# A change to a kernel

A Trainium2 kernel in raw Bass. Each change is traced through the code before it is run; then its result is given, and at the end why.

## The inputs

The reference program's inputs, by name, type and shape:

~~~text
x: float32 [4, 512, 256]
ctx_1024: float32 [4, 512, 256]
g_xattn: float32 [1]
g_ffn: float32 [1]
L0_xattn_Wq: float32 [256, 256]
L0_xattn_bq: float32 [256]
L0_xattn_Wk: float32 [256, 256]
L0_xattn_bk: float32 [256]
L0_xattn_Wv: float32 [256, 256]
L0_xattn_bv: float32 [256]
L0_xattn_Wo: float32 [256, 256]
L0_xattn_bo: float32 [256]
L0_ffn_w_router: float32 [256, 8]
L0_ffn_fc1_w: float32 [8, 256, 512]
L0_ffn_fc2_w: float32 [8, 256, 256]
L0_ffn_gate_w: float32 [256, 512]
L0_ffn_up_w: float32 [256, 512]
L0_ffn_down_w: float32 [512, 256]
~~~

## The kernel

This version passes the check below. Parts that the changes do not touch are left out, as marked.

~~~python
from contextlib import ExitStack
import concourse.bass as bass
from concourse import mybir
P = 128
ALU = mybir.AluOpType
ACT = mybir.ActivationFunctionType
AX = mybir.AxisListType
F32 = mybir.dt.float32
F32R = mybir.dt.float32r
U32 = mybir.dt.uint32
I32 = mybir.dt.int32
def flamingo_layer(nc, x, ctxT, g_xattn, g_ffn, WqT, bq, WkT, bk, WvT, bv, WoT, bo,
                   w_router, fc1_w, fc2_w, gate_w, up_w, down_w, out):
    B, S, D = x.shape
    H = 16
    DK = D // H
    T = B * S
    NT = T // P
    TB = S // P
    DC = D // P
# ... lines 21 to 25 left out
    G = 4
# ... lines 27 to 33 left out
    KS = TERMS * DK
    KM = KS + 2
    VW = 2 * DK
    VS = DK + 1
# ... lines 38 to 50 left out
    q_scr = nc.dram_tensor("q_parts", (B, 2, D, S), F32, kind="Internal").ap()
    k_scr = nc.dram_tensor("k_parts", (B, 2, D, S), F32, kind="Internal").ap()
    TURNED = GROUPS - 2
    r_scr = nc.dram_tensor("o_scales", (TURNED, G, S), F32, kind="Internal").ap()
# ... lines 55 to 60 left out
    with ExitStack() as stack:
        def sb(name, shape, dt=F32):
            return stack.enter_context(nc.sbuf_tensor(name, shape, dt))
        def sem(name):
            return stack.enter_context(nc.semaphore(name))
        def sems(name, n):
            return [sem(f"{name}{i}") for i in range(n)]
        ident = sb("ident", [P, P])
        before = sb("before", [P, P])
        ones = sb("ones", [P, P])
        W = {n: sb(f"w_{n}", [P, DC, D]) for n in "qkvo"}
# ... lines 72 to 86 left out
        CH = sb("CH", [P, NT, DT])
        ZERO = sb("ZERO", [P, DT])
        stats = sb("stats", [P, NT, 6])
        mv = sb("mv", [P, NT, 2])
        var_eps = sb("var_eps", [P, NT])
        rstd = sb("rstd", [P, NT])
        minus_half = sb("minus_half", [P, NT])
        with nc.sbuf_tensor("QK", [P, 8192], F32R) as QK:
            pass
        R1 = sb("R1", [P, 8192])
        R2 = sb("R2", [P, 8192])
        R3 = sb("R3", [P, 8192])
        R4 = sb("R4", [P, NT * VROW + 1024])
        PS = stack.enter_context(nc.psum_tensor("PS", [P, 8, 512], F32))
        fc1 = R3[:, :].rearrange("p (c e n) -> p c e n", c=DC, e=E)
        XN = R2[:, 0:2048].rearrange("p (s t d) -> p s t d", s=2, t=TB)
        XNT = R2[:, 2048:4096].rearrange("p (s c n) -> p s c n", s=2, c=DC)
        CT = R2[:, 4096:6144].rearrange("p (s c n) -> p s c n", s=2, c=DC)
        QP = R3[:, 4096:8192].rearrange("p (j a n) -> p j a n", j=4, a=2)
        QS = [QK[:, 1024 * g:1024 * (g + 1)].rearrange("p (h n) -> p h n", h=2) for g in range(NG)]
        KST = [QK[:, 4096 + 1024 * g:4096 + 1024 * (g + 1)].rearrange("p (h n) -> p h n", h=2) for g in range(NG)]
        PT = R2[:, :].rearrange("p (k h n) -> p k h n", k=TB, h=G)
        VA = R4[:, 0:NT * VROW].rearrange("p (t w) -> p t w", t=NT)
        PART = [R3[:, 2560 + 512 * n:2560 + 512 * (n + 1)] for n in range(TB - 1)]
        OT = [R4[:, NT * VROW + 512 * i:NT * VROW + 512 * (i + 1)] for i in range(2)]
        nmax = sb("nmax", [P, 2, G * TB])
        nmax_parts = sb("nmax_parts", [P, 2, 2, G * TB])
        mturned = sb("mturned", [P, 2, 2 * G * TB])
        mparts = sb("mparts", [2 * G * TB, 2, P])
# ... lines 116 to 122 stand in the diff
        H2T = R1[:, 0:4096].rearrange("p (c n) -> p c n", c=DC)
        SG = R2[:, 4096:5120].rearrange("p (s n) -> p s n", s=2)
        HS = R1[:, 4096:8192].rearrange("p (s c n) -> p s c n", s=2, c=IC)
        XG = R4[:, 3072:3072 + UN * DT].rearrange("p (s d) -> p s d", s=UN)
        XGT = R4[:, 768:1536].rearrange("p (s d) -> p s d", s=UN)
        HE = R4[:, 1536:2304].rearrange("p (s d) -> p s d", s=UN)
        HET = R4[:, 2304:3072].rearrange("p (s d) -> p s d", s=UN)
        SE = R2[:, 5120:5888].rearrange("p (s d) -> p s d", s=UN)
        YE = R2[:, 5888:6656].rearrange("p (s d) -> p s d", s=UN)
        FU1 = R2[:, 0:4096].rearrange("p (g c n) -> p g c n", g=UP, c=DC)
        FU2 = R1[:, 4096:6144].rearrange("p (g c n) -> p g c n", g=UP, c=IE // P)
        GA = R3[:, :].rearrange("p (t k d) -> p t k d", t=NT, k=2)
        LG = sb("LG", [P, NT, E])
        mx8 = sb("mx8", [P, NT, 8])
        ix8 = sb("ix8", [P, NT, 8], U32)
        ixf = sb("ixf", [P, NT, 2])
        io8 = sb("io8", [P, E])
        io16 = sb("io16", [P, NT])
        io40 = sb("io40", [P, WHOLE])
        unit_at = sb("unit_at", [P, MIXED])
        unit_io = sb("unit_io", [1, 2, UP * MIXED])
        io4 = sb("io4", [P, UP])
        ecap = sb("ecap", [P, E])
        OH = sb("OH", [P, NT, 2, E])
        OHS = sb("OHS", [P, NT, E])
        PRE = sb("PRE", [P, NT + 1, E])
        RK = sb("RK", [P, TB, E])
        PM = sb("PM", [P, NT, 2, E])
        posf = sb("posf", [P, NT, 2])
# ... lines 152 to 168 left out
        eid = sb("eid", [1, WHOLE], I32)
        row = sb("row", [1, WHOLE], I32)
        unit_eid = sb("unit_eid", [1, UP * MIXED], I32)
        unit_row = sb("unit_row", [1, UP * MIXED], I32)
        pad = sb("pad", [1, E], I32)
        sc = sb("sc", [P, 4, NT])
        scg = sb("scg", [P, 2, NT])
        w_in = {n: sem(f"w_in_{n}") for n in ("q", "k", "v", "o", "router", "shared", "fc1", "fc2", "bias", "small")}
        x_in = sems("x_in", B)
        ct_in = sems("ct_in", 2)
        const_ready, consts, units_io = sem("const_ready"), sem("consts"), sem("units_io")
        fu1_dve, fu1_act, fu2_dve, fu2_act = (sem(n) for n in ("fu1_dve", "fu1_act", "fu2_dve", "fu2_act"))
        scaled = sem("scaled")
        ln_stats, ln_mv, ln_ve, ln_rstd = sem("ln_stats"), sem("ln_mv"), sem("ln_ve"), sem("ln_rstd")
        xn_ready, xt_done, xnt_ready = sem("xn_ready"), sem("xt_done"), sem("xnt_ready")
        qk_done, v_done = sem("qk_done"), sem("v_done")
        wq_scaled = sem("wq_scaled")
        high_ready, low_ready, full_ready = sem("high_ready"), sem("low_ready"), sem("full_ready")
        qp_out = sems("qp_out", 4)
        va_ready = sem("va_ready")
        bv_ready, bvo_done, bo_scaled = sem("bv_ready"), sem("bvo_done"), sem("bo_scaled")
        va_ones = sem("va_ones")
        ld_group = sems("ld_group", NG)
        kones = sem("kones")
        smax_done, max_ready = sems("smax_done", 2), sem("max_ready")
        high_max, split_ready, turned_max, m_ready = sem("high_max"), sem("split_ready"), sem("turned_max"), sem("m_ready")
        m_in = sems("m_in", 2)
        summed = sem("summed")
        st_done, exp_done, pv_done, sums_out = sems("st_done", 2), sem("exp_done"), sem("pv_done"), sem("sums_out")
        ot_t, rden_ready, ctx_ready = sem("ot_t"), sem("rden_ready"), sem("ctx_ready")
        ctx_in = sems("ctx_in", 2)
        den_in, scale_out = sems("den_in", 2), sems("scale_out", 2)
        scale_ready, scale_in, ctx_scaled = sem("scale_ready"), sems("scale_in", 2), sem("ctx_scaled")
        ct_t, wo_done, x1_ready = (sem(n) for n in ("ct_t", "wo_done", "x1_ready"))
        ctt_ready, h2t_ready = sems("ctt_ready", DC), sems("h2t_ready", DC)
        wr_zero, lt_done, lt_ready = sem("wr_zero"), sem("lt_done"), sem("lt_ready")
        tg_bo_ready, x_biased = sem("tg_bo_ready"), sem("x_biased")
        h2_ready, h2_t, lg_done, lg_ready = (sem(n) for n in ("h2_ready", "h2_t", "lg_done", "lg_ready"))
        dve_route, chosen, ranked, placed = sem("dve_route"), sem("chosen"), sem("ranked"), sem("placed")
        counted, table_ready, gap_ready, exp_sc = sem("counted"), sem("table_ready"), sem("gap_ready"), sem("exp_sc")
        tokens_in, token_of, dest_ready, combined = (sem(n) for n in ("tokens_in", "token_of", "dest_ready", "combined"))
        zero_ready, zero_out, padded, scattered = sem("zero_ready"), sem("zero_out"), sem("padded"), sem("scattered")
        gu_done, silu_ready, hs_ready, down_done, base_ready = (sem(n) for n in ("gu_done", "silu_ready", "hs_ready", "down_done", "base_ready"))
        xg_in = sems("xg_in", UN)
        xg_t, xgt_ready, h1_done, se_ready, he_ready, he1 = (sem(n) for n in ("xg_t", "xgt_ready", "h1_done", "se_ready", "he_ready", "he1"))
        he_t, het_ready, y_done, y_ready = (sem(n) for n in ("he_t", "het_ready", "y_done", "y_ready"))
        y_out = sems("y_out", UN)
        ga_in = sems("ga_in", B)
        tile_ready, out_done = sem("tile_ready"), sem("out_done")
        block = stack.enter_context(nc.Block())
        def wait(eng, s, n):
            if not isinstance(n, int) or n > 0:
                eng.wait_ge(s, n)
        def mixed(j):
            return j in MIXED_AT
        def rows_in(j):
            return sum(16 * UP if mixed(i) else 16 for i in range(j % UN, j + 1, UN))
        def table_column(j):
            return WHOLE + MIXED_AT.index(j) if mixed(j) else WHOLE_AT.index(j)
        def units(m):
            return range(UP * m, UP * (m + 1))
        STEPS = GROUPS * TB
        EARLY = 7 * G
        EARLY_J = ((0, 0, 0, 0), (0, 0, 0, 0), (2, 2, 4, 4), (4, 4, 4, 4))
        def max_tile(n):
# ... lines 234 to 250 left out
        def ring_bank(*name):
            return (TURN_OF[name] + 2) % 4
# ... lines 253 to 287 left out
        def ctt(b, c):
            n = DC * b + c
            return CTX[:, n, :] if n < TURNED // 2 else CTT
        def times(i):
            return 16 * (i // 2 + 1)
        def pack_heads(queue, i, heads, done):
            for j in heads:
                at = G * DK * (i % 2) + DK * j
                queue.dma_start(CTX[at:at + DK, i // 2, :], OT[i % 2][P // G * j:P // G * j + DK, :]).then_inc(done[i % 2], 16)
        @block.sync
        def _(sp):
            sp.dma_start(CT[:, 0, :, :], ctxT[:, 0:S].rearrange("(c p) n -> p c n", p=P)).then_inc(ct_in[0], 16)
            sp.dma_start(W["k"][:, :, :], WkT.rearrange("(c p) n -> p c n", p=P)).then_inc(w_in["k"], 16)
            sp.dma_start(W["q"][:, :, :], WqT.rearrange("(c p) n -> p c n", p=P)).then_inc(w_in["q"], 16)
            sp.dma_start(CT[:, 1, :, :], ctxT[:, S:2 * S].rearrange("(c p) n -> p c n", p=P)).then_inc(ct_in[1], 16)
# ... lines 303 to 310 left out
            sp.dma_start(W["o"][:, :, :], WoT.rearrange("(c p) n -> p c n", p=P)).then_inc(w_in["o"], 16)
# ... lines 312 to 320 left out
            def load_group(i, pieces=range(UNIT)):
                b, g = divmod(i, NG)
                if i >= NG:
                    for r in range(2):
                        sp.wait_ge(st_done[r], G // 2 * TB * (i - NG + 1))
                else:
                    sp.wait_ge(kones, g + 1)
                rows = slice(g * G * DK, (g + 1) * G * DK)
                for piece in pieces:
                    t, r = divmod(piece, 2)
                    at = slice(HALF * r + t * DK, HALF * r + (t + 1) * DK)
                    sp.dma_start(QS[g][at, :, :].bitcast(F32),
                                 q_scr[b, Q_PART[t], rows, :].rearrange("(h r d) n -> r d h n", r=2, d=DK)[r])\
                      .then_inc(ld_group[g], 16)
                    sp.dma_start(KST[g][at, :, :].bitcast(F32),
                                 k_scr[b, K_PART[t], rows, :].rearrange("(h r d) n -> r d h n", r=2, d=DK)[r])\
                      .then_inc(ld_group[g], 16)
            def load_max(i):
                sp.wait_ge(m_ready, TB * (i + 1))
                for part in range(2):
                    sp.dma_start(QS[i % NG][KS + part:P:HALF, :, :].bitcast(F32).rearrange("p h n -> p (h n)"),
                                 mparts[G * TB * part:G * TB * (part + 1), i % 2, :]).then_inc(m_in[i % 2], 16)
            def load_sums(i):
                sp.wait_ge(summed, (TB - 1) * (i + 1))
                sp.dma_start(DENS[:, i % 2, :], OT[i % 2][DK:P:P // G, :].rearrange("j (q n) -> j q n", n=G * TB)).then_inc(den_in[i % 2], 16)
            def store_scale(i):
                sp.wait_ge(scale_ready, i + 1)
                sp.dma_start(r_scr[i].rearrange("j (q n) -> (j q) n", n=G * TB), SCALE[:, i % 2, :]).then_inc(scale_out[i % 2], 16)
            def load_scale(i):
# ... lines 350 to 357 stand in the diff
                for c in range(DC):
                    sp.dma_start(fc1[:, c, e, :], fc1_w[e, c * P:(c + 1) * P, :].rearrange("e p n -> p e n"))\
                      .then_inc(w_in["fc1"], 16)
                for c in range(IE // P):
                    sp.dma_start(fc2[:, c, e, :], fc2_w[e, c * P:(c + 1) * P, :].rearrange("e p n -> p e n"))\
                      .then_inc(w_in["fc2"], 16)
            EXPERTS_AT = {GROUPS - NG: (0,), GROUPS - 2: (1, 2)}
            store_parts(0)
            parts_stored(0)
            load_group(0)
            store_parts(1)
            load_group(1)
            store_parts(2)
            load_group(2, range(0, 4))
            load_max(0)
            load_group(2, range(4, UNIT))
            load_group(3)
            store_parts(3)
            for i in range(GROUPS):
                if i and (i + 3) % NG == 0 and i + 3 < GROUPS:
                    parts_stored((i + 3) // NG)
                if 0 < i and i + 3 < GROUPS:
                    load_group(i + 3, (0, 1))
                    sp.wait_ge(exp_done, G * (TB * i + 1))
                    load_group(i + 3, range(2, UNIT))
                if i + 1 < GROUPS:
                    load_max(i + 1)
                if 0 <= i - 1 < TURNED:
                    load_sums(i - 1)
                if 0 <= i - 2 < TURNED:
# ... lines 388 to 399 left out
                if i == GROUPS - 1:
                    sp.wait_ge(zero_ready, 3)
                    sp.dma_start(slot_x[E * CAP:ROWS, :].rearrange("(n p) d -> p n d", p=P),
                                 ZERO[:, :].unsqueeze(1).to_broadcast([P, SPARE, DT])).then_inc(zero_out, 16)
# ... lines 404 to 448 left out
            for b in range(B):
                sp.dma_start(GA[:, b * TB:(b + 1) * TB, :, :].rearrange("p t k d -> p t (k d)"),
                             token_y[2 * b * S:2 * (b + 1) * S, :].rearrange("(t p k) d -> p t (k d)", p=P, k=2))\
# ... lines 452 to 462 left out
        def _(pool):
# ... lines 464 to 507 left out
                nc.gpsimd.tensor_tensor(nmax_parts[:, i % 2, 1, :], nmax[:, i % 2, :], nmax_parts[:, i % 2, 0, :],
                                        ALU.subtract).then_inc(split_ready, 1)
            def max_rows(i):
                pool.wait_ge(turned_max, i + 1)
                if i >= 2:
                    pool.wait_ge(summed, (TB - 1) * (i - 1))
                    pool.wait_ge(m_in[i % 2], 32 * (i // 2))
                for k in range(TB):
                    at = slice(32 * k, 32 * (k + 1))
                    nc.gpsimd.tensor_copy(mparts[:, i % 2, at], mturned[at, i % 2, :]).then_inc(m_ready, 1)
                pool.wait_ge(m_ready, TB * (i + 1))
            pool.wait_ge(kones, NG)
            pool.wait_ge(w_in["small"], 64)
            for c in range(DC):
                nc.gpsimd.tensor_scalar(bv_wide[:, c, :], ones[:, :], bv_col[:, c:c + 1], None, ALU.mult).then_inc(bv_ready, 1)
            pool.wait_ge(bv_ready, DC)
            pool.wait_ge(scaled, 3)
            nc.gpsimd.tensor_scalar(tg_bo[:, :], bo_row[:, :], tg[:, 0:1], None, ALU.mult).then_inc(bo_scaled, 1)
            pool.wait_ge(bo_scaled, 1)
            def rest_of_parts(b, j):
                pool.wait_ge(full_ready, 4 * (b - 2) + j + 1)
                pool.wait_ge(low_ready, 4 * b + j)
                nc.gpsimd.tensor_tensor(QP[:, j, 1, :], QP[:, j, 1, :], QP[:, j, 0, :], ALU.subtract).then_inc(low_ready, 1)
            def rstd_second(b):
                pool.wait_ge(ln_ve, B + b + 1)
                sl = slice(b * TB, (b + 1) * TB)
                nc.gpsimd.tensor_tensor(rstd[:, sl], var_eps[:, sl], minus_half[:, sl], ALU.pow).then_inc(ln_rstd, 1)
                pool.wait_ge(wo_done, 2 * (b + 1))
                nc.gpsimd.iota(CH[:, sl, D], [[2 * P, TB]], base=2 * P * TB * b, channel_multiplier=2,
                               allow_small_or_imprecise_dtypes=True).then_inc(tokens_in, 1)
            def scale_context(n):
# ... lines 539 to 545 stand in the diff
                for t in (b * TB + n for n in tiles):
                    for k in range(2):
                        nc.gpsimd.indirect_dma_start(slot_x, bass.IndirectOffsetOnAxis(ap=pos[:, t, k:k + 1], axis=0),
                                                     CH[:, t, :], None).then_inc(scattered, 16)
            nc.gpsimd.memset(taken[:, E:E + 1], 0.0).then_inc(units_io, 1)
            nc.gpsimd.iota(io4[:, :], [[UR, UP]], base=0, channel_multiplier=0,
                           allow_small_or_imprecise_dtypes=True).then_inc(units_io, 1)
            for g in range(UP):
                pool.wait_ge(units_io, 2 + g)
                nc.gpsimd.iota(unit_at[UR * g:UR * (g + 1), :], [[UP, MIXED]], base=g, channel_multiplier=0,
                               allow_small_or_imprecise_dtypes=True).then_inc(units_io, 1)
            pool.wait_ge(units_io, 2 + UP)
            nc.gpsimd.iota(unit_io[:, 0, :], [[1, UP * MIXED]], base=0, channel_multiplier=0,
                           allow_small_or_imprecise_dtypes=True).then_inc(units_io, 1)
            nc.gpsimd.iota(unit_io[:, 1, :], [[UR, UP * MIXED]], base=0, channel_multiplier=0,
                           allow_small_or_imprecise_dtypes=True).then_inc(units_io, 1)
            pool.wait_ge(units_io, 4 + UP)
            for b in (2, 3):
                for j in range(4):
                    if b == 3 and j == 1:
                        split_max(0)
                        pool.wait_ge(low_ready, 4 * b + j)
                        max_rows(0)
                    rest_of_parts(b, j)
            pool.wait_ge(xn_ready, NT)
            pool.wait_ge(tg_bo_ready, 1)
            def bias_x(tiles):
                for t in tiles:
                    nc.gpsimd.tensor_tensor(X[:, t, :], X[:, t, :], tg_bo[:, :], ALU.add).then_inc(x_biased, 1)
            def pack_out(i):
                pool.wait_ge(summed, (TB - 1) * (i + 1))
                pack_heads(pool, i, (0, 1, 2, 3), ctx_in)
            def add_part(i, kt):
                pool.wait_ge(sums_out, TB * i + kt + 1)
                pool.wait_ge(summed, (TB - 1) * i + kt - 1)
                nc.gpsimd.tensor_tensor(OT[i % 2], OT[i % 2], PART[kt - 1], ALU.add).then_inc(summed, 1)
            for i in range(TURNED + 1):
                if i:
                    add_part(i - 1, 3)
                split_max(i + 1)
                max_rows(i + 1)
                if i:
# ... lines 588 to 598 stand in the diff
            scale_context(TURNED // 2 - 2)
            add_part(TURNED, 2)
            add_part(TURNED, 3)
            rstd_second(1)
            scale_context(TURNED // 2 - 1)
            add_part(TURNED + 1, 1)
            add_part(TURNED + 1, 2)
            add_part(TURNED + 1, 3)
            scatter(0, (0,))
            rstd_second(2)
            scatter(0, (1, 2, 3))
            scatter(1, (0, 1))
            rstd_second(3)
            scatter(1, (2, 3))
            for b in range(2, B):
                scatter(b)
            for j in range(SLOTS):
                pool.wait_ge(dest_ready, j + 1)
                pool.wait_ge(y_ready, j + 1)
                nc.gpsimd.indirect_dma_start(token_y, bass.IndirectOffsetOnAxis(ap=dest[:, j:j + 1], axis=0),
                                             YE[:, j % UN, :], None).then_inc(y_out[j % UN], 16)
        @block.scalar
        def _(act):
            act.dma_start(W["v"][:, :, :], WvT.rearrange("(c p) n -> p c n", p=P)).then_inc(w_in["v"], 16)
            act.dma_start(X[:, 0:TB, :], x[0].rearrange("(t p) d -> p t d", p=P)).then_inc(x_in[0], 16)
            for t_, src in ((bias_qk[:, 0, :], bq), (bias_qk[:, 1, :], bk)):
                act.dma_start(t_, src).then_inc(w_in["bias"], 16)
            def v_copy(b, at_bank, h):
                act.wait_ge(v_done, 2 * b + h + 1)
                at = slice(b * TB + 2 * h, b * TB + 2 * h + 2)
                nc.scalar.copy(VA[:, at, 0:H * VS].rearrange("p t (h w) -> p t h w", w=VS)[:, :, :, 0:DK],
                               at_bank.rearrange("p (t h w) -> p t h w", t=2, w=DK)).then_inc(va_ready, 1)
            act.wait_ge(va_ones, 1)
            v_copy(0, PS[:, v_bank(0, 0), :], 0)
            v_copy(0, PS[:, v_bank(0, 1), :], 1)
# ... lines 634 to 638 left out
            for c in range(DC):
                nc.scalar.activation(W["q"][:, c, :], W["q"][:, c, :], ACT.Copy, scale=0.25).then_inc(wq_scaled, 1)
            def xnt_copy(b):
                if b >= 2:
                    act.wait_ge(qk_done, 4 * (b - 1))
# ... lines 644 to 648 left out
            def first_part(b, j):
                act.wait_ge(qk_done, 4 * b + j + 1)
# ... lines 651 to 657 left out
            def load_context(b):
                act.wait_ge(v_done, 2 * (b - 1))
                act.dma_start(CT[:, b % 2, :, :], ctxT[:, b * S:(b + 1) * S].rearrange("(c p) n -> p c n", p=P)).then_inc(ct_in[b % 2], 16)
            for b in range(B):
                if b == 2:
                    for h in range(2):
                        v_copy(b, PS[:, v_bank(b, h), :], h)
                    act.wait_ge(w_in["small"], 64)
                    nc.scalar.activation(tg[:, :], gates[:, :], ACT.Tanh).then_inc(scaled, 1)
                first_part(b, 0)
                first_part(b, 1)
                if b + 2 < B:
                    load_context(b + 2)
                if b == 0:
                    xnt_copy(0)
                    v_copy(1, PS[:, v_bank(1, 0), :], 0)
                if 0 < b < B - 1:
                    xnt_copy(b + 1)
                first_part(b, 2)
                first_part(b, 3)
                if b == 0:
                    xnt_copy(1)
                if b == 0:
                    v_copy(1, PS[:, v_bank(1, 1), :], 1)
            def sums_copy(n):
                i, kt = divmod(n, TB)
                act.wait_ge(pv_done, n + 1)
                if kt == 0 and 2 <= i < TURNED + 2:
                    act.wait_ge(ctx_in[i % 2], G * times(i - 2))
                    act.wait_ge(den_in[i % 2], times(i - 2))
                if kt and i:
                    act.wait_ge(summed, (TB - 1) * (i - 1) + kt)
                nc.scalar.copy(PART[kt - 1] if kt else OT[i % 2], PS[:, ring_bank("sums", n), :]).then_inc(sums_out, 1)
            def h2t_first(b):
                act.wait_ge(h2_t, 2 * b + 1)
                nc.scalar.copy(H2T[:, 0, b * S:(b + 1) * S], PS[:, bank("h2_t", b, 0), :]).then_inc(h2t_ready[0], 1)
            for i in range(GROUPS):
                for kt in range(TB):
                    for j in range(G):
                        act.wait_ge(st_done[j % 2], G // 2 * (TB * i + kt) + j // 2 + 1)
                        if i:
# ... lines 699 to 710 stand in the diff
            def silu(b, c):
                n = IC * b + c
                act.wait_ge(gu_done, n + 1)
                if n >= 2:
                    act.wait_ge(hs_ready, n - 1)
                nc.scalar.activation(SG[:, n % 2, :], PS[:, gu_bank(n, 0), :], ACT.Silu).then_inc(silu_ready, 1)
            silu(0, 0)
            silu(0, 1)
            h2t_first(2)
            silu(0, 2)
            silu(0, 3)
            h2t_first(3)
            for b in range(1, BE):
                for c in range(IC):
                    silu(b, c)
                if b == 1:
                    act.wait_ge(gap_ready, 1)
                    nc.scalar.activation(sc[:, 1, :], sc[:, 0, :], ACT.Exp).then_inc(exp_sc, 1)
            act.wait_ge(xg_t, 1)
            nc.scalar.copy(XGT[:, 0, :], PS[:, 0, 0:D]).then_inc(xgt_ready, 1)
            def hidden_copy(j, u):
                act.wait_ge(he_t, j + 1)
                nc.scalar.copy(HET[:, u, :], PS[:, 4, 0:IE]).then_inc(het_ready, 1)
            fu_act = [act.alloc_register(f"fu_act_{g}") for g in (2, 3)]
            def unit_expert(register):
                return bass.ds(act.snap(register, min_val=0, max_val=E - 1), 1)
            def unit_first(m, c):
                act.wait_ge(h1_done, MIXED_AT[m] - UN + 1)
                if c == 0:
# ... lines 740 to 749 left out
            for j in range(SLOTS):
                u = j % UN
                act.wait_ge(h1_done, j + 1)
                wait(act, he_ready, j - UN + 1)
# ... lines 754 to 770 left out
        def _(dve):
# ... lines 772 to 780 left out
            def normalise(b, n0, dst, ready):
                dve.wait_ge(ln_rstd, n0 + b + 1)
                for t in range(TB):
                    tt = b * TB + t
                    nc.vector.tensor_scalar(dst(t), X[:, tt, :], mv[:, tt, 0:1], rstd[:, tt:tt + 1],
                                            ALU.subtract, ALU.mult).then_inc(ready, 1)
# ... lines 787 to 835 left out
            def scale_of(i):
# ... lines 837 to 839 left out
                nc.vector.reciprocal(SCALE[:, i % 2, :], DENS[:, i % 2, :]).then_inc(scale_ready, 1)
            def denominators(i):
# ... lines 842 to 845 left out
                nc.vector.reciprocal(rden[:, i % 2, :, :], o[:, :, :, DK]).then_inc(rden_ready, 1)
            def head_out(i):
                dve.wait_ge(rden_ready, i - TURNED + 1)
                o = PS[:, 7, :].rearrange("p (q h w) -> p q h w", q=TB, h=G)
                nc.vector.tensor_tensor(
                    LAST[:, :, (i - TURNED) * G * DK:(i - TURNED + 1) * G * DK].rearrange("p q (h w) -> p q h w", h=G),
                    o[:, :, :, 0:DK], rden[:, i % 2, :, :].unsqueeze(3).to_broadcast([P, TB, G, DK]),
                    ALU.mult).then_inc(ctx_ready, 1)
            def bias_row():
                dve.wait_ge(bo_scaled, 1)
                dve.wait_ge(bvo_done, 1)
                nc.vector.scalar_tensor_tensor(out=tg_bo[:, :], in0=PS[:, 3, 0:D], scalar=tg[:, 0:1], in1=tg_bo[:, :],
                                               op0=ALU.mult, op1=ALU.add).then_inc(tg_bo_ready, 1)
# ... lines 859 to 861 left out
            def residual(b, halves=(0, 1)):
                dve.wait_ge(x_biased, TB * (b + 1))
                for h in halves:
                    dve.wait_ge(wo_done, 2 * b + h + 1)
                    tt = slice(b * TB + 2 * h, b * TB + 2 * h + 2)
                    nc.vector.scalar_tensor_tensor(out=X[:, tt, :], in0=PS[:, bank("wo", b, h), :].rearrange("p (t d) -> p t d", t=2),
                                                   scalar=tg[:, 0:1], in1=X[:, tt, :], op0=ALU.mult, op1=ALU.add)\
# ... lines 869 to 872 left out
            def h2t_second(b):
# ... lines 874 to 876 left out
                nc.vector.tensor_copy(H2T[:, 1, b * S:(b + 1) * S], PS[:, bank("h2_t", b, 1), :]).then_inc(h2t_ready[1], 1)
# ... lines 878 to 887 left out
            def hidden(b, c):
# ... lines 889 to 892 left out
                nc.vector.tensor_tensor(HS[:, b % 2, c, :], SG[:, n % 2, :], PS[:, gu_bank(n, 1), :], ALU.mult)\
                    .then_inc(hs_ready, 1)
            def shared_out(b, h):
                dve.wait_ge(down_done, 2 * b + h + 1)
                tt = slice(b * TB + 2 * h, b * TB + 2 * h + 2)
                nc.vector.scalar_tensor_tensor(out=X[:, tt, :], in0=PS[:, 6 + h, :].rearrange("p (t d) -> p t d", t=2),
                                               scalar=tg[:, 1:2], in1=X[:, tt, :], op0=ALU.mult, op1=ALU.add)\
                    .then_inc(base_ready, 1)
            def shared_tile(t):
                dve.wait_ge(down_done, 2 * (B - 1) + t + 1)
                nc.vector.scalar_tensor_tensor(out=X[:, NT - TB + t, :], in0=PS[:, down_bank(B - 1, t), 0:D],
                                               scalar=tg[:, 1:2], in1=X[:, NT - TB + t, :], op0=ALU.mult, op1=ALU.add)\
# ... lines 905 to 915 left out
            def choose(b):
# ... lines 917 to 923 left out
                step(nc.vector.tensor_tensor(OH[:, sl, :, :], io8[:, :].unsqueeze(1).unsqueeze(1).to_broadcast([P, TB, 2, E]),
                                             ixf[:, sl, :].unsqueeze(3).to_broadcast([P, TB, 2, E]), ALU.is_equal))
# ... lines 926 to 933 left out
            def place(b):
                sl = slice(b * TB, (b + 1) * TB)
                dve.wait_ge(ranked, b + 1)
                step(nc.vector.tensor_tensor(RK[:, :, :], PS[:, bank("rank", b), 0:TB * E].rearrange("p (t e) -> p t e", t=TB),
                                             ecap[:, :].unsqueeze(1).to_broadcast([P, TB, E]), ALU.add))
                step(nc.vector.tensor_tensor(PM[:, sl, :, :], OH[:, sl, :, :],
                                             RK[:, :, :].unsqueeze(2).to_broadcast([P, TB, 2, E]), ALU.mult))
# ... lines 941 to 943 left out
            def tabulate():
                dve.wait_ge(counted, 1)
                total = PS[:, bank("count", 0), 0:E]
                step(nc.vector.tensor_tensor(cnt_gt[:, :, :], total.unsqueeze(2).to_broadcast([P, E, NT]),
                                             io16[:, :].unsqueeze(1).to_broadcast([P, E, NT]), ALU.is_ge))
                nc.vector.tensor_tensor(pad[:, :], PS[0:1, bank("count", 0), 0:E], ecap[0:1, :], ALU.add).then_inc(table_ready, 1)
                step(nc.vector.tensor_reduce(tl[:, 0, :], cnt_gt[:, :, :], AX.X, ALU.add))
                many([nc.vector.scalar_tensor_tensor(out=rest_of[:, :], in0=tl[:, 0, :], scalar=-float(P), in1=total,
                                                     op0=ALU.mult, op1=ALU.add),
                      nc.vector.tensor_scalar(hop[:, 0, :], tl[0:1, 0, :], -float(P), float(CAP), ALU.mult, ALU.add)])
                summed(tl)
                step(nc.vector.tensor_tensor(ge[:, 0, 0:WHOLE, :], io40[:, :].unsqueeze(2).to_broadcast([P, WHOLE, E]),
                                             tl[:, 3, :].unsqueeze(1).to_broadcast([P, WHOLE, E]), ALU.is_ge))
                many([nc.vector.tensor_tensor(ge[0:1, 1, 0:WHOLE, :], ge[0:1, 0, 0:WHOLE, :],
                                              hop[:, 0, :].unsqueeze(1).to_broadcast([1, WHOLE, E]), ALU.mult),
                      nc.vector.tensor_reduce(eidf[:, 0:WHOLE], ge[:, 0, 0:WHOLE, :], AX.X, ALU.add)])
                step(nc.vector.tensor_reduce(rowf[:, 0:WHOLE], ge[0:1, 1, 0:WHOLE, :], AX.X, ALU.add))
                nc.vector.scalar_tensor_tensor(out=row[:, :], in0=io40[0:1, :], scalar=float(P), in1=rowf[:, 0:WHOLE],
                                               op0=ALU.mult, op1=ALU.add).then_inc(table_ready, 1)
# ... lines 963 to 967 left out
            def tabulate_units():
                dve.wait_ge(units_io, 4 + UP)
                dve.wait_ge(table_ready, 3)
                many([nc.vector.tensor_tensor(rest_gt[:, :, :], rest_of[:, :].unsqueeze(2).to_broadcast([P, E, UP]),
                                              io4[:, :].unsqueeze(1).to_broadcast([P, E, UP]), ALU.is_gt),
                      nc.vector.tensor_scalar(capped[:, :], tl[:, 3, :], float(WHOLE), float(P), ALU.min, ALU.mult)])
# ... lines 974 to 976 left out
                step(nc.vector.scalar_tensor_tensor(out=un[:, 2, :], in0=tl[:, 0, :], scalar=float(UP), in1=un[:, 1, :],
                                                    op0=ALU.mult, op1=ALU.add))
                step(nc.vector.scalar_tensor_tensor(out=un[:, 0, :], in0=taken[:, 0:E], scalar=-1.0 / UR, in1=un[:, 2, :],
                                                    op0=ALU.mult, op1=ALU.add))
                many([nc.vector.tensor_scalar(hop[:, 1, :], un[0:1, 0, :], -float(UR), float(CAP), ALU.mult, ALU.add),
# ... lines 982 to 984 left out
                many([nc.vector.tensor_tensor(gem[:, :, :], unit_at[:, :].unsqueeze(2).to_broadcast([P, MIXED, E]),
                                              un[:, 3, :].unsqueeze(1).to_broadcast([P, MIXED, E]), ALU.is_ge),
                      nc.vector.tensor_tensor(ge[0:1, 0, :, :], unit_io[:, 0, :].unsqueeze(2).to_broadcast([1, UP * MIXED, E]),
                                              un[0:1, 3, :].unsqueeze(1).to_broadcast([1, UP * MIXED, E]), ALU.is_ge)])
                many([nc.vector.tensor_reduce(eidf[:, WHOLE:SLOTS], gem[:, :, :], AX.X, ALU.add),
                      nc.vector.tensor_reduce(ueidf[:, :], ge[0:1, 0, :, :], AX.X, ALU.add),
                      nc.vector.tensor_tensor(ge[0:1, 1, :, :], ge[0:1, 0, :, :],
                                              hop[:, 0, :].unsqueeze(1).to_broadcast([1, UP * MIXED, E]), ALU.mult)])
# ... lines 993 to 1079 left out
            def scales():
# ... lines 1081 to 1083 left out
                step(nc.vector.tensor_tensor(sc[:, 0, :], sc[:, 1, :], sc[:, 3, :], ALU.mult))
                step(nc.vector.tensor_scalar(scg[:, 0, :], sc[:, 3, :], tg[:, 1:2], None, ALU.mult))
                step(nc.vector.tensor_scalar(scg[:, 1, :], sc[:, 0, :], tg[:, 1:2], None, ALU.mult))
            def slot_result(j):
                u = j % UN
                dve.wait_ge(y_done, j + 1)
                wait(dve, y_out[u], j // UN * 16)
# ... lines 1091 to 1116 left out
            for j in range(SLOTS):
                it, u = divmod(j, UN)
                dve.wait_ge(se_ready, j + 1)
                wait(dve, he_t, j - UN + 1)
                nc.vector.tensor_tensor(HE[:, u, :], SE[:, u, :], PS[:, 1 + u, IE:I2], ALU.mult).then_inc(he_ready, 1)
# ... lines 1122 to 1137 left out
            def combine(t):
                dve.wait_ge(ga_in[t // TB], 16)
                dve.wait_ge(base_ready, 2 * min(t // TB + 1, B - 1))
                nc.vector.scalar_tensor_tensor(out=X[:, t, :], in0=GA[:, t, 0, :], scalar=scg[:, 0, t:t + 1],
                                               in1=X[:, t, :], op0=ALU.mult, op1=ALU.add).then_inc(combined, 1)
                dve.wait_ge(combined, t + 1)
                nc.vector.scalar_tensor_tensor(out=X[:, t, :], in0=GA[:, t, 1, :], scalar=scg[:, 1, t:t + 1],
                                               in1=X[:, t, :], op0=ALU.mult, op1=ALU.add).then_inc(tile_ready, 1)
# ... lines 1146 to 1160 left out
        def _(pe):
# ... lines 1162 to 1175 left out
            def scores_for_max(n):
# ... lines 1177 to 1189 left out
                wait(pe, max_ready, max_user(n))
# ... lines 1191 to 1206 left out
            def value_rows(b, h, tiles=(0, 1)):
# ... lines 1208 to 1213 left out
                for t in (2 * h + n for n in tiles):
                    for c in range(DC):
                        last = mm(PS[:, v_bank(b, h), (t % 2) * D:(t % 2 + 1) * D], CT[:, b % 2, c, t * P:(t + 1) * P],
                                  W["v"][:, c, :], start=(c == 0), stop=(c == DC - 1))
                    if t % 2:
                        last.then_inc(v_done, 1)
            def chunk(b, j):
# ... lines 1221 to 1233 left out
                w, src = (W["k"], CT) if j < 2 else (W["q"], XNT)
# ... lines 1235 to 1237 left out
                last.then_inc(qk_done, 1)
                early_scores(EARLY_J[b][j])
            def bias_product():
# ... lines 1241 to 1243 left out
                for c in range(DC):
                    last = mm(PS[:, 3, 0:D], bv_wide[:, c, :], W["o"][:, c, :], start=(c == 0), stop=(c == DC - 1))
# ... lines 1246 to 1269 left out
            def last_value_rows(h, n):
                if n == 0:
                    turn_free("v", h)
                if n == 0 and h == 0:
                    pe.wait_ge(full_ready, 7)
                t = 2 * h + n
                for c in range(DC):
                    last = mm(PS[:, ring_bank("v", h), n * D:(n + 1) * D], CT[:, (B - 1) % 2, c, t * P:(t + 1) * P],
                              W["v"][:, c, :], start=(c == 0), stop=(c == DC - 1))
                if n:
                    last.then_inc(v_done, 1)
            def values(i, kt):
# ... lines 1282 to 1289 left out
                for j in range(G):
                    last = mm(PS[32 * j:32 * j + VW, ring_bank("sums", n), :], VA[:, b * TB + kt, (g * G + j) * VS:(g * G + j) * VS + VW], PT[:, kt, j, :],
                              start=True, stop=True, tile_position=(0, 32 * j))
                last.then_inc(pv_done, 1)
            def out_transpose(i):
                pe.wait_ge(summed, (TB - 1) * (i + 1))
                pe.wait_ge(max_ready, maxima(G * TB * GROUPS))
                wait(pe, ctx_ready, i - TURNED)
# ... lines 1298 to 1322 left out
            def out_projection(b, halves=(0, 1)):
                pe.wait_ge(w_in["o"], 16)
                pe.wait_ge(ctx_scaled, min(DC * (b + 1), TURNED // 2))
                if b == B - 1:
                    pe.wait_ge(ctt_ready[1], 1)
                for h in halves:
                    bank_free("wo", b, h)
                    for t in range(2):
                        for c in range(DC):
                            last = mm(PS[:, bank("wo", b, h), t * D:(t + 1) * D],
                                      ctt(b, c)[:, (2 * h + t) * P:(2 * h + t + 1) * P],
                                      W["o"][:, c, :], start=(c == 0), stop=(c == DC - 1))
# ... lines 1335 to 1343 left out
            def router(b):
# ... lines 1345 to 1348 left out
                for t in range(TB):
                    for c in range(DC):
                        last = mm(PS[32 * t:32 * (t + 1), bank("router", b), 0:P], wr[:, c, :],
                                  H2T[:, c, b * S + t * P:b * S + (t + 1) * P],
# ... lines 1353 to 1371 left out
                    h2_transpose(0)
                if n == 3:
                    out_projection(2, (0,))
                    router(0)
                if n == 4:
                    router_rows(0)
                    out_projection(2, (1,))
                    h2_transpose(1)
                if n == 5:
                    rank(0)
                    router(1)
            pe.wait_ge(consts, 9)
            for i in range(GROUPS):
                b, g = divmod(i, NG)
                pe.wait_ge(m_in[i % 2], 32 * (i // 2 + 1))
                if i < NG:
                    pe.wait_ge(kones, g + 1)
                def scores(kt, j):
                    n = G * (TB * i + kt) + j
                    if n == 1:
                        pe.wait_ge(tg_bo_ready, 1)
                    if n == 2:
                        pe.wait_ge(full_ready, 8)
                    turn_free("score", TB * i + kt, j)
                    h, r = divmod(j, 2)
                    at = slice(HALF * r, HALF * r + KM)
                    mm(PS[:, ring_bank("score", TB * i + kt, j), :], KST[g][at, h, kt * P:(kt + 1) * P], QS[g][at, h, :],
                       start=True, stop=True).then_inc(st_done[r], 1)
                for kt in range(TB):
# ... lines 1401 to 1411 stand in the diff
                        scores_for_max(n + 1)
                    if i == 0 and kt < 2:
                        last_value_rows(kt, 1)
                    scores(kt, 3)
                    if kt:
                        values(i, kt - 1)
                    elif i:
                        values(i - 1, TB - 1)
                    if kt == 1 and i > TURNED:
                        out_transpose(i - 1)
                    tail(TB * i + kt - TAIL)
            values(GROUPS - 1, TB - 1)
            def gate_or_up(b, c, k):
                n = IC * b + c
                if k == 0:
                    if n == 0:
                        pe.wait_ge(w_in["shared"], 48)
                        pe.wait_ge(exp_done, G * TB * GROUPS)
                    if n == 1:
                        pe.wait_ge(sums_out, STEPS)
                    if c == 0:
                        for d in range(DC):
                            pe.wait_ge(h2t_ready[d], b + 1)
                    if n >= 2:
                        pe.wait_ge(hs_ready, n - 1)
                w = (wgate, wup)[k]
                for d in range(DC):
                    last = mm(PS[:, gu_bank(n, k), :], w[:, d, c * P:(c + 1) * P], H2T[:, d, b * S:(b + 1) * S],
                              start=(d == 0), stop=(d == DC - 1))
# ... lines 1441 to 1507 left out
            def transpose_rows(j):
                u = j % UN
                pe.wait_ge(xg_in[u], rows_in(j))
                wait(pe, xgt_ready, j)
# ... lines 1512 to 1514 left out
            def transpose_hidden(j):
                u = j % UN
                pe.wait_ge(he_ready, j + 1)
                wait(pe, het_ready, j)
# ... lines 1519 to 1521 left out
            def first_product(j):
                u = j % UN
                pe.wait_ge(xgt_ready, j + 1)
                wait(pe, he_ready, j - UN + 1)
# ... lines 1526 to 1539 left out
            def second_product(j):
                u = j % UN
                pe.wait_ge(het_ready, j + 1)
                wait(pe, y_ready, j - UN + 1)
# ... lines 1544 to 1595 left out
def kernel(**inputs):
# ... lines 1597 to 1600 left out
    B, S, D = a['x'].shape
    laid = [
        a['x'],
        a['ctx_1024'].reshape(B * S, D).T,
# ... lines 1605 to 1616 left out
    args.append(nc.dram_tensor("out_dram", (B, S, D), F32, kind="ExternalOutput").ap())
# ... lines 1618 to 1620 left out
~~~

## The check

Each version is built for the chip and then run in the instruction-level simulator with its race detector on. The run must end, and the outputs must be finite and agree with the reference within bounds. A version can fail by a data race, a semaphore race, a deadlock, NaN or inf, wrong values, a read of memory that it has not written, or a refusal by the build. The simulator fills memory that was never written with NaN and refuses most reads of bytes that still belong to an earlier tile.

## Change 1, to the kernel above

~~~diff
--- before.py
+++ after.py
@@ -116,7 +116,7 @@
         rden = sb("rden", [P, 2, TB, G])
         DENS = sb("DENS", [P, 2, G * TB])
         SCALE = sb("SCALE", [P, 2, G * TB])
-        SCALES = W["v"][:, :, :].rearrange("p c d -> p (c d)")
+        SCALES = [W[n][:, :, :].rearrange("p c d -> p (c d)") for n in "vq"]
         CTX = CH[:, :, :].rearrange("p t d -> p (t d)")[:, 24:24 + TURNED // 2 * S].rearrange("p (n s) -> p n s", s=S)
         LAST = W["k"][:, :, :].rearrange("p c d -> p (c d)").rearrange("p (q w) -> p q w", q=TB)
         CTT = R4[:, 0:512]
@@ -350,8 +350,10 @@
                 sp.wait_ge(scale_out[i % 2], times(i))
                 if i == 0:
                     sp.wait_ge(v_done, 2 * B)
-                wait(sp, ctx_scaled, i // 2)
-                sp.dma_start(SCALES[64 * (i % 2):64 * (i % 2 + 1), :],
+                if i == 2:
+                    sp.wait_ge(qk_done, 4 * B)
+                wait(sp, ctx_scaled, i // 2 - 1)
+                sp.dma_start(SCALES[i // 2 % 2][64 * (i % 2):64 * (i % 2 + 1), :],
                              r_scr[i].unsqueeze(1).to_broadcast([G, DK, S])).then_inc(scale_in[i % 2], 16)
             def load_expert(e):
                 e = slice(e, e + 1)
@@ -539,7 +541,7 @@
                 for h in range(2):
                     pool.wait_ge(ctx_in[h], 16 * G * (n + 1))
                     pool.wait_ge(scale_in[h], 16 * (n + 1))
-                nc.gpsimd.tensor_tensor(CTX[:, n, :], CTX[:, n, :], SCALES, ALU.mult).then_inc(ctx_scaled, 1)
+                nc.gpsimd.tensor_tensor(CTX[:, n, :], CTX[:, n, :], SCALES[n % 2], ALU.mult).then_inc(ctx_scaled, 1)
             def scatter(b, tiles=(0, 1, 2, 3)):
                 pool.wait_ge(tokens_in, 2 + b)
                 pool.wait_ge(placed, b + 1)
@@ -588,11 +590,11 @@
                     pack_out(i - 1)
                 else:
                     bias_x(range(4))
+                if i >= 5 and i % 2:
+                    scale_context((i - 5) // 2)
                 if i < 12:
                     bias_x(range(4 + i, 5 + i))
                 add_part(i, 1)
-                if i >= 5 and i % 2:
-                    scale_context((i - 5) // 2)
                 if i < TURNED:
                     add_part(i, 2)
             rstd_second(0)
@@ -699,12 +701,12 @@
                             act.wait_ge(pv_done, TB * (i - 1) + kt + 1)
                         if i == 0 and kt == 2 and j == 2:
                             act.wait_ge(v_done, 2 * B)
+                        if i == 0 and kt < 2 and j == 3:
+                            v_copy(B - 1, PS[:, ring_bank("v", kt), :], kt)
                         nc.scalar.activation(PT[:, kt, j, :], PS[:, ring_bank("score", TB * i + kt, j), :], ACT.Exp).then_inc(exp_done, 1)
                         n = TB * i + kt - TAIL
                         if j == 3 and n in (2, 4):
                             h2t_first(n // 2 - 1)
-                    if i == 0 and kt < 2:
-                        v_copy(B - 1, PS[:, ring_bank("v", kt), :], kt)
                     if TB * i + kt:
                         sums_copy(TB * i + kt - 1)
             sums_copy(STEPS - 1)
@@ -1401,11 +1403,11 @@
                     pairs = pairs_at(i, kt)
                     scores(kt, 0)
                     scores(kt, 1)
+                    if i == 0 and kt < 2:
+                        last_value_rows(kt, 0)
                     for n in pairs[0:1]:
                         scores_for_max(n)
                         scores_for_max(n + 1)
-                    if i == 0 and kt < 2:
-                        last_value_rows(kt, 0)
                     scores(kt, 2)
                     for n in pairs[1:2]:
                         scores_for_max(n)
~~~

### Trace

Step 1. The hunks.
- `SCALES` becomes a list of two [P, 512] views, over `W["v"]` and now `W["q"]`.
- `load_scale(i)` adds a `qk_done` wait at i == 2, loosens the `ctx_scaled` wait from `i // 2` to `i // 2 - 1`, and picks the buffer by `i // 2 % 2`. Its increment stays on `scale_in[i % 2]`.
- `scale_context(n)` reads `SCALES[n % 2]`.
- Pool loop: `scale_context((i - 5) // 2)` moves ahead of `bias_x` and `add_part(i, 1)`.
- ScalarE: for i == 0, kt < 2, `v_copy(B - 1, ...)` moves from after all four exps to before the exp of j == 3.
- TensorE: `last_value_rows(kt, 0)` moves ahead of the first pair of `scores_for_max`.

Step 2. Sizes. D = 256 follows from `fc1`, `W` and the two-chunk waits, with DC = 2 and S = 512. `W["q"]` is [P, 2, 256], so its flat view is [P, 512], the same as `CTX[:, n, :]`. H = 16 and G = 4 give NG = 4. B = 4 gives GROUPS = 16 and TURNED = 14, so n runs 0..6. All operands are fp32 in SBUF with start partition 0, legal on Pool. No space is added.

Step 3. Can the scale land in `W["q"]` while the weights are still needed? The readers in `chunk` are TensorE matmuls that end in `last.then_inc(qk_done, 1)`, four per b, so `sp.wait_ge(qk_done, 4 * B)` at 16 covers all of them. The ScalarE write of `W["q"]` by 0.25 is early and feeds those products. i = 2 is the first use of buffer 1, and i = 3 follows on the same queue. No printed line uses `W["q"]` later. This overwrite is ordered.

Step 4. Is the data buffer reused safely? load_scale(4) and (5) write `SCALES[0]` for n = 2 and wait `ctx_scaled` >= 1, that is, scale_context(0) has finished reading. load_scale(6) writes `SCALES[1]` and waits for 2, that is, scale_context(1). load_scale(12) waits for 5, that is, scale_context(4). The bytes are double-buffered correctly.

Step 5. Are the semaphores double-buffered as well? `scale_in` is indexed by `i % 2`, so load_scale(0), (2), (4) all add 16 to `scale_in[0]`, and (1), (3), (5) to `scale_in[1]`. The consumer waits `pool.wait_ge(scale_in[h], 16 * (n + 1))`. For n = 0 this is 16, meant for load_scale(0).
Before the change load_scale(2) waited `ctx_scaled` >= 1. scale_context(0) had then already passed its wait on 16, so only load_scale(0) could have met it. Now the value is 2 // 2 - 1 = 0, and the helper `wait` emits nothing for n <= 0. The question is what else orders the completion of load_scale(0) before the issue of load_scale(2).

Step 6. The other paths into load_scale(2).
- `scale_out[0]` >= 32: completion of store_scale(0) and (2), which write `r_scr`. They count the two stores, not load_scale(0)'s increment on `scale_in[0]`.
- store_scale(2) waits `scale_ready` >= 3, from `reciprocal` over `DENS` and `SCALE`. Those buffers depend on `den_in` and `scale_out`; part of `scale_of` is left out, but no printed line there waits on `scale_in`.
- `qk_done` >= 16 is long past.
- load_sums(2) and (3) wait `summed`, counted by Pool additions on `OT`. ScalarE's `sums_copy` waits `ctx_in` and `den_in`, not `scale_in`.
- load_max(5), in sync trip i = 4, waits `m_ready` 24, from max_rows(5) in Pool trip 4. scale_context(0) is in Pool trip 5. Even load_max(6) needs only max_rows(6), which Pool issues before scale_context(0) in trip 5.
The only printed waiter on `scale_in` is `scale_context`. The exact call site of load_scale(2) lies in left-out lines 388-399. A lag of two or three trips both leave load_scale(2) unordered; a lag of four would order it.

Step 7. What follows. Both loads come from the sync queue. The Trainium skill's DMA page says completion is not FIFO per issuing engine, and that two DMAs in flight sharing one semaphore let a wait for 16 pass on a mixture of their increments. For load_scale(0) and (2), step 6 found nothing that orders the later increment on `scale_in[0]` after the first one or after the wait for 16. The same holds for load_scale(2) against (4) at the wait for 32: load_scale(4) needs `ctx_scaled` >= 1, which proves `scale_in[0]` >= 16 only, not 32. So the fault recurs through the loop.

Step 8. Does `ctx_in` have the same ambiguity after the Pool move? pack_out(2) waits `summed` from group 2. That needs `sums_copy` at i = 2, kt = 0, which waits `ctx_in[0]` at G * 16 = 64. The first four DMAs are complete before the next four start, so those counts are unambiguous. `scale_in` lacks this kind of link.

Step 9. Can the Pool move block? scale_context(0) in trip 5 needs pack_out(0), pack_out(1), load_scale(0) and load_scale(1), all of groups 0 and 1. None needs add_part(5, 1). scale_context(4) in trip 13 needs load_scale(9), which waits `ctx_scaled` >= 3, met in trip 9. No cycle is seen.

Step 10. ScalarE and TensorE moves. `v_copy(3, ..., kt)` waits `v_done` 7 + kt, incremented by `last_value_rows(kt, 1)`, which TensorE issues before `scores(kt, 3)`. The exps for j = 0..2 precede it on ScalarE, so neither side waits on the exp of j = 3. The earlier `last_value_rows(0, 0)` waits `full_ready` 7 before the first maxima scores; whether VectorE needs those scores first is in left-out lines, as is `TURN_OF`. No fault can be shown there.

Step 11. Weighing. Buffer contents are guarded, but the semaphore serving them is not split with them. The dropped `ctx_scaled` wait was also what kept successive increments on `scale_in` apart. The forecast is a semaphore race at the `scale_in` wait in `scale_context`. The remaining uncertainty is the hidden call site of `load_scale` and the hidden ring order.

Verdict before the run: it fails with a semaphore race (chance of passing: 14 in 100).

### Result

The version failed with a semaphore race.

~~~text
SemaphoreRace: SP (I-297) increments semaphore 176:scale_in0 from 16 to 32 and is not ordered after Pool (I-1466)'s wait for it >= 16, which can be met by SP (I-236) (incremented it to 16) and also by this update: on hardware the wait may pass after either.
~~~

## Trying a fix

Steps 5 to 7 found this fault: I-297 matches `load_scale(2)`, I-236 `load_scale(0)`, I-1466 the wait for 16 on `scale_in[0]` in `scale_context(0)`. A repair can complete each load before the next increment on its semaphore; a wait in `load_scale` covers both parities.

~~~diff
--- before.py
+++ after.py
@@ -354,4 +354,5 @@
                     sp.wait_ge(qk_done, 4 * B)
                 wait(sp, ctx_scaled, i // 2 - 1)
+                wait(sp, scale_in[i % 2], 16 * (i // 2))
                 sp.dma_start(SCALES[i // 2 % 2][64 * (i % 2):64 * (i % 2 + 1), :],
                              r_scr[i].unsqueeze(1).to_broadcast([G, DK, S])).then_inc(scale_in[i % 2], 16)
~~~

`load_scale(i)` is now issued only after all 16 * (i // 2) earlier increments on its semaphore, so each increment is ordered after those that `scale_context` counts. The wait asks only for loads already issued by the same queue, so it adds no cycle, and no semaphore or buffer is added. Both scale buffers stay in use and `ctx_scaled` still guards their reuse. The remaining risk is a later fault resting on left-out lines, which the first message hid. Chance of passing: 88 in 100.

The patched version passed the check.

The run confirms that finishing the earlier load of the same parity before the next is issued removes the race; it does not show what a chip does, as the patched version was not run on one. It is a cure and leaves load 2 free to go ahead of `scale_context(0)`. Four semaphores chosen by `i % 4` would avoid the added wait. Matching the message to loads 0 and 2 is likely rather than proved, since the call site is left out. The hunks that move work were not tested alone.

## Why change 1 failed

An increment that a wait does not count is safe when it is ordered after the wait, or after the increments that the wait counts. `wait(sp, ctx_scaled, i // 2)` gave the first order in the kernel before the change; the added wait gives the second. The Trainium skill's DMA page is the source for the mixed count.

The trace in hindsight. The forecast was right. Step 5 decided it, with step 6 ruling out the printed side paths and step 7 giving the mixed count. Step 6 leaned on the unprinted call site of `load_scale`; the message settles that the later increment is unordered, if it is load 2's. Step 10 leaned on the unprinted `TURN_OF` and left a gap: the moved `v_copy` stands behind `act.wait_ge(st_done[j % 2], ...)` for j = 3, a wait on `scores(kt, 3)` that the step did not weigh. The patched version keeps that placement and passed, so the wait closes no cycle in the simulated run.

To carry over. When a change splits a DMA destination into two buffers and relaxes the wait by one round, check that the completion semaphores are split too, or that each new increment follows either the consumer's wait or the increments which that wait counts.
